# A change to a kernel

A Trainium2 kernel in raw Bass. Each change is traced through the code before it is run; then its result is given, and at the end why.

## The inputs

From the reference program:

~~~python
kernel_name = 'mk_conv_preact_d1_conv_nhwc256_de0d3d'
~~~

The reference program's inputs, by name, type and shape:

~~~text
x: float32 [4, 64, 64, 256]
L0_conv_coarse: float32 [4, 32, 32, 256]
L0_conv_attend_w: float32 [256, 256]
L0_conv_select_w: float32 [256, 256]
L0_conv_offset_w: float32 [512, 512]
L0_conv_om_w: float32 [3, 3, 512, 216]
L0_conv_om_b: float32 [216]
L0_conv_dcn_w: float32 [3, 3, 256, 256]
L0_conv_dcn_b: float32 [256]
~~~

## The kernel

This version passes the check below. Parts that the changes do not touch are left out, as marked.

~~~python
import concourse.bass as bass
from concourse import mybir
from contextlib import ExitStack
B, H, W, C = 4, 64, 64, 256
HC = H // 2
NG, NK = 8, 9
GK = NG * NK
NOM = 3 * GK
OMC = NOM // 2
CH = C // 128
HP = H + 2
CP = HC + 2
WIN = 8
WQ = WIN * WIN
LIMIT = 5.0
PADLO = 3
NWIN = 5
PADC = 42
SB = 8
NS = B * SB
ST = H * B // 4
SI = H // 4
# ... lines 23 to 34 left out
NT = 9
UNITS = 4
GH = NG // 2
def pad_rows(e, coarse, cpad, padded):
    hi = PADLO + HC
    for b in range(B):
        e.dma_start(cpad[b, PADLO:hi, PADLO:hi, :], coarse[b]).then_inc(padded, 16)
    for edge, rows in ((coarse[:, 0:1], cpad[:, 0:PADLO]), (coarse[:, HC - 1:HC], cpad[:, hi:PADC])):
        e.dma_start(rows[:, :, PADLO:hi, :].rearrange("b y x c -> b y (x c)"),
                    edge.rearrange("b y x c -> b y (x c)").broadcast_to([B, rows.shape[1], HC * C])).then_inc(padded, 16)
def pad_columns(e, cpad, rows_padded, padded):
    hi = PADLO + HC
    e.wait_ge(rows_padded, 16 * (B + 2))
    rows = cpad.rearrange("b y x c -> (b y) x c")
    for src, first, end in ((PADLO, 0, PADLO), (hi - 1, hi, PADC)):
        e.dma_start(rows[:, first:end, :], rows[:, src:src + 1, :].broadcast_to([B * PADC, end - first, C])
                    ).then_inc(padded, 16)
def statistics_and_weights(nc, x, attend_w, om_w, offset_w, ident_d, gmean_d, wf, wc, scale, shift):
    NT = 4
    NBUF = 4
    with ExitStack() as ctx:
        sb = lambda name, shape, dt=f32: ctx.enter_context(nc.sbuf_tensor(name, shape, dt))
        sem = lambda name: ctx.enter_context(nc.semaphore(name))
        ident = sb("ident0", [128, 128])
# ... lines 59 to 62 left out
        omw = sb("omw", [128, NK, NT, NOM])
# ... lines 64 to 69 left out
        bank = lambda name: ctx.enter_context(nc.psum_tensor(name, [128, 512], f32))
        wps = [bank(f"wps{i}") for i in range(2)]
        xps = [bank(f"xps{i}") for i in range(4)]
        small = bank("small")
        consts, w_loaded, omw_loaded = sem("consts"), sem("w_loaded"), sem("omw_loaded")
        x_loaded = [sem(f"x_loaded{i}") for i in range(NBUF)]
        turned, turned_out, merged, merged_out, w_hi = (
            sem(n) for n in ("turned", "turned_out", "merged", "merged_out", "w_hi"))
        row_sums = sem("row_sums")
        x_turned, counted = sem("x_turned"), sem("counted")
        chain, gm_done, gv_done, sd_done, att_done, gate_done = (
            sem(n) for n in ("chain", "gm_done", "gv_done", "sd_done", "att_done", "gate_done"))
# ... lines 82 to 88 stand in the diff
        FIRST_MID = len(products)
        products += [(h, mid[:, j - 1, dx], 0.5, [w_[:, h, j, dx] for w_ in wf])
                     for j in (1, 2) for h in range(CH) for dx in range(3)]
        PER = -(-len(products) // (NS // NBUF - 1))
        @block.sync
        def _(sp):
            sp.dma_start(ident[:], ident_d).then_inc(w_loaded, 16)
            sp.dma_start(ow[:], offset_w.rearrange("(i p) m -> p i m", p=128)).then_inc(w_loaded, 16)
            for n in range(NBUF):
                sp.dma_start(chunk[n][:], x_v[n]).then_inc(x_loaded[n], 16)
            sp.dma_start(omw[:], om_w.rearrange("u v (m p) o -> p (u v) m o", p=128)).then_inc(omw_loaded, 16)
            sp.dma_start(gmean[:], gmean_d).then_inc(consts, 16)
            sp.dma_start(att[:], attend_w.rearrange("(h p) f -> p h f", p=128)).then_inc(consts, 16)
# ... lines 102 to 106 left out
        def turn_weights(pe):
            pe.wait_ge(w_loaded, 32)
            for m in range(NT):
# ... lines 110 to 114 left out
                last.then_inc(turned, 1)
        def merge(pe, n):
# ... lines 117 to 119 left out
            rows, taps, _, _ = products[n]
# ... lines 121 to 130 left out
        def _(pe):
# ... lines 132 to 162 left out
        def _(act):
# ... lines 164 to 168 left out
        def _(pool):
            row = lambda dy: omw[:, 3 * dy:3 * dy + 3]
# ... lines 171 to 177 left out
        def _(dve):
            def count(g):
                for h in range(CH):
                    dve.wait_ge(x_turned, 2 * g + h + 1)
                    nc.vector.bn_stats(st[:, h, g // SB, g % SB, :], xps[2 * (g % 2) + h][:]).then_inc(counted, 1)
            def split(n):
                _, _, factor, parts = products[n]
                dve.wait_ge(merged, n + 1)
                made = wps[n % 2][:, 0:NOM]
                nc.vector.tensor_scalar(parts[0], made, factor, None, ALU.mult).then_inc(w_hi, 1)
                dve.wait_ge(w_hi, n + 1)
                nc.vector.scalar_tensor_tensor(out=parts[1], in0=made, scalar=factor, in1=parts[0].bitcast(f32),
                                               op0=ALU.mult, op1=ALU.subtract).then_inc(merged_out, 1)
            for m in range(NT):
                dve.wait_ge(turned, m + 1)
# ... lines 193 to 201 left out
            def link(ins, n):
                ins.then_inc(chain, 1)
# ... lines 204 to 215 left out
            link(nc.vector.tensor_scalar(flat(var), small[:, 8:16], GN_EPS, None, ALU.add), 6)
            dve.wait_ge(sd_done, 1)
            link(nc.vector.reciprocal(rstd[:], sd[:]), 7)
            link(nc.vector.tensor_tensor(mfine[:], dev[:], rstd[:], ALU.mult), 8)
            dve.wait_ge(gate_done, 1)
            link(nc.vector.scalar_tensor_tensor(out=flat(scale), in0=flat(gate), scalar=1.0, in1=flat(rstd),
                                                op0=ALU.add, op1=ALU.mult), 9)
            link(nc.vector.scalar_tensor_tensor(out=flat(shift), in0=flat(mg), scalar=-1.0, in1=flat(scale),
# ... lines 224 to 236 stand in the diff
        r = sb("r", [128, CH, 512])
# ... lines 238 to 264 stand in the diff
            end = c + NG
            if c // OMC == (end - 1) // OMC:
                return [(c, 0, NG)]
            return [(c, 0, OMC - c), (OMC, OMC - c, end - OMC)]
        def stored_before(b, n):
            own = (n - n % 2) // 2
            return 16 * (STORES * b + 8 * own + (3 if n % 2 == 0 and own else 0))
        def product(j):
            return conv[j // 2][0:OMC, 256 * (j % 2):256 * (j % 2) + 256]
        def w(e, sm, v):
            if not isinstance(v, int) or v > 0:
# ... lines 276 to 281 stand in the diff
            batch(0)
            between()
            with e.Fori(1, B - 1) as b:
                batch(b)
            batch(B - 1)
        block = ctx.enter_context(nc.Block())
        @block.sync
# ... lines 289 to 298 stand in the diff
                    at, step = (2 * k + t, 2 * NK) if t < 2 else (2 * GK + k, NK)
                    for c, first, m in bias_pieces(TAPC * k + NG * t):
                        src = bass.AP(tensor=om_b.tensor, offset=at + step * first, ap=[[step, m], [1, 1]])
                        sp.dma_start(omb[c % OMC:c % OMC + m, c // OMC:c // OMC + 1], src).then_inc(s["biased"], 16)
            def store_offsets(b, n):
                i = n % 2
                if known(b * SB + n):
                    w(sp, "omT_done", 2 * (b * SB + n + 1))
                    image = om_d[bass.ds(b, 1)].rearrange("o c y x -> (o c) y x")
                    def put(channels, y, x, part, o, own_rows, own_cols):
                        sp.dma_start(image[channels, y, x], omT[i][part, o, own_rows, own_cols]).then_inc(om_stored[i], 16)
                    def at(k, m=1):
                        c = TAPC * k
                        return slice(c, c + TAPC * m), slice(c % OMC, c % OMC + TAPC * m), c // OMC
                    rows, everything = slice(1 + 8 * n, 9 + 8 * n), slice(0, 8)
                    first, last = slice(0, 1), slice(W - 1, W)
# ... lines 315 to 317 left out
                    with nc.allow_non_contiguous_dma(reason="edge columns"):
# ... lines 319 to 322 left out
                        if n in (0, SB - 1):
                            own, beyond = (slice(0, 1), slice(0, 1)) if n == 0 else (slice(7, 8), slice(H + 1, H + 2))
                            here, there = (0, 6) if n == 0 else (6, 0)
                            src, dst = at(here, 3), at(there, 3)
                            put(dst[0], beyond, slice(1, W + 1), src[1], src[2], own, slice(0, W))
                            west, east = at(here), at(here + 2)
                            put(at(there + 2)[0], beyond, left, west[1], west[2], own, first)
                            put(at(there)[0], beyond, right, east[1], east[2], own, last)
            def batch(b):
                for n in range(SB):
# ... lines 333 to 341 stand in the diff
            for i in range(2):
                sp.wait_ge(om_stored[i], 16 * B * STORES)
        @block.tensor
        def _(pe):
            def turn_x(g, i):
                if known(g):
                    pe.wait_ge(x_ready[i % 2], 8 * (g - i % 2) + 16)
                    for h in range(CH):
                        w(pe, "r_done", 2 * (g - 1) + h + 1)
                        for t in range(4):
# ... lines 352 to 364 stand in the diff
                    w(pe, "xn_done", g + 1)
                    for fo in range(CH):
                        for h in range(CH):
                            last = nc.tensor.matmul(cal[fo][:], sel[:, h, 128 * fo:128 * fo + 128], xn[:, h, :],
# ... lines 369 to 389 stand in the diff
                for j in range(4):
                    k = 0
                    for wp, ip in PARTS:
                        for h in range(CH):
                            for dx in range(3):
                                last = nc.tensor.matmul(product(j), wf[wp][:, h, j, dx, OMC * o:OMC * (o + 1)],
                                                        fine[i % 2][ip][:, j, h, :, dx:dx + W],
                                                        start=(k == 0), stop=(k == 17))
# ... lines 398 to 435 stand in the diff
                        w(act, "x_turned", 2 * g + h + 1)
                        w(act, "r_done", 2 * (g - 1) + h + 1)
                        nc.scalar.copy(xs[:, h, :], cal[h][:]).then_inc(s["xs_done"], 1)
            def keep_slab(g, i):
                if known(g):
                    w(act, "mixed", 4 * (g - 1))
                    for fo in range(CH):
                        w(act, "cal_done", 2 * g + fo + 1)
                        nc.scalar.copy(slab[i % 2][:, fo, 1:9, 1:W + 1],
                                       cal[fo][:].rearrange("p (y x) -> p y x", y=8)).then_inc(s["slab_done"], 1)
            def keep_fine(g, i):
                if known(g):
                    w(act, "conv_done", 2 * (g - 1))
# ... lines 449 to 493 stand in the diff
                    pool.dma_start(r_d.rearrange("(h p) x -> p h x", p=128)[:, :, bass.ds(RPAD + 512 * g, 512)], r[:]
                                   ).then_inc(r_stored, 16)
            store_r(0, 0)
            store_r(1, 1)
            def batch(b):
                for n in range(SB):
                    g = b * SB + n
                    store_r(g + 2, n + 2)
            loop(pool, batch)
            pool.wait_ge(r_stored, 16 * NS)
        @block.vector
        def _(dve):
            def normalise(g, i, b):
                if known(g):
                    w(dve, "xs_done", 2 * (g + 1))
                    for h in range(CH):
# ... lines 510 to 545 stand in the diff
                    for fo in range(CH):
                        w(dve, "slab_done", 2 * g + fo + 1)
                        nc.vector.tensor_tensor(r[:, fo, :], cal[fo][:], xs[:, fo, :], ALU.add).then_inc(s["r_done"], 1)
            def halo(g, i):
                if known(g):
                    n = i % SB
                    own, before = slab[i % 2], slab[(i - 1) % 2]
                    if n == 0:
                        last = nc.vector.memset(own[:, :, 0, :], 0.0)
# ... lines 555 to 559 left out
                    last.then_inc(s["halo_done"], 1)
            def mix_rows(g, i):
                if known(g):
# ... lines 563 to 565 left out
                    def second_part(j):
                        w(dve, "fine_hi", 4 * g + j + 1)
                        nc.vector.tensor_tensor(fine[i % 2][1][:, j], mix[j % 2][:], fine[i % 2][0][:, j].bitcast(f32),
                                                ALU.subtract).then_inc(s["fine_lo"], 1)
                    for j, (a, op, b2) in enumerate(operands):
                        w(dve, "fine_lo", 4 * g + j - 1)
                        nc.vector.tensor_tensor(mix[j % 2][:], d(a), d(b2), op).then_inc(s["mixed"], 1)
                        if j > 0:
                            second_part(j - 1)
                    second_part(3)
            def rows_before(n):
                p = 4 * n % NRING
                return ((0, p, 1), (1, p, 3)) if n == 0 else ((0, NRING - 1, 1), (1, 0, 3)) if p == 0 else ((0, p - 1, 4),)
            def rows_after(n):
# ... lines 580 to 590 stand in the diff
                         ((0, 3.0, before), (0, 1.0, before)),
                         ((1, 1.0, before), (1, 1.0, after)),
                         ((2, 1.0, after), (2, 3.0, after)))
                for k, pair in enumerate(terms):
                    w(dve, "part_term", TERMS * g + k)
                    for t, (dy, factor, rows) in enumerate(pair):
                        for at, place, m in rows:
                            add_to = pr(t, at, m) if k > 0 else zr((0, 2)[t], place, m)
                            last = nc.vector.scalar_tensor_tensor(out=pr(t, at, m), in0=zr(dy, place, m), scalar=factor,
                                                                  in1=add_to, op0=ALU.mult, op1=ALU.add)
                    last.then_inc(s["part_term"], 1)
                w(dve, "part_term", TERMS * (g + 1))
                if n in (0, SB - 1):
# ... lines 604 to 609 stand in the diff
                    nc.vector.tensor_reduce(ext[:, :, bass.ds(g, 1)], omT[i % 2][:].rearrange("p o y x -> p o (y x)"),
# ... lines 611 to 648 stand in the diff
                    mix_rows(g + 1, n + 1)
                    normalise(g + 3, n + 3, b + (n + 3) // SB)
                    farthest(g - 1, n - 1)
                    add_products(b, n, 1)
            loop(dve, batch)
            farthest(NS - 1, SB - 1)
# ... lines 655 to 661 stand in the diff
            dve.wait_ge(s["flagged"], 3)
            nc.vector.tensor_scalar(flag[:], worst[:], LIMIT, None, ALU.is_gt).then_inc(s["flagged"], 1)
def sample_and_project(nc, cpad, om_d, r_d, dcn_w, dcn_b, ident_d, coords_d, flag, out):
    ctx = ExitStack()
    with ctx:
        sb = lambda name, shape, dt=f32: ctx.enter_context(nc.sbuf_tensor(name, shape, dt))
        sem = lambda name: ctx.enter_context(nc.semaphore(name))
        ident = sb("ident2", [128, 128])
# ... lines 670 to 673 left out
        bias = sb("bias", [128, CH])
# ... lines 675 to 678 left out
        lo = sb("lo", [128, 2, 2, GK])
        hi = om[:].rearrange("p x c -> p (x c)")[:, 0:4 * GK].rearrange("p (t x k) -> p t x k", t=2, x=2)
# ... lines 681 to 695 left out
        bank = lambda name: ctx.enter_context(nc.psum_tensor(name, [128, 512], f32))
        tb = [bank(f"tb{i}") for i in range(2)]
# ... lines 698 to 700 left out
        consts, tabled, const_set = (sem(n) for n in ("consts2", "tabled", "const_set"))
        wd_loaded = [sem(f"wd_loaded{h}") for h in range(CH)]
# ... lines 703 to 711 left out
        def keep_tables(dve):
            at = 0
            for table, rows in ((base_y, ST), (ctr_y, ST), (base_x, 2), (ctr_x, 2), (ctr_all, NWIN)):
                flat = table[:].rearrange("p a b -> p (a b)")
# ... lines 716 to 733 left out
        def load_offsets(e, s, shifted, signal):
            at = (s // SI) * ((NOM * HP - SI * 4) * HP) + s * (4 * HP)
            if not isinstance(at, int):
                at = e.snap(at)
            for k in range(NK):
                dy, dx = (k // 3 - 1, k % 3 - 1) if shifted else (0, 0)
                c = TAPC * (k % 5)
                for hx in range(2):
                    src = bass.AP(tensor=om_d.tensor,
# ... lines 743 to 798 left out
        PER = 3 * GH
        def tap_products(q, b, d, u):
            shape = [128, PER, WIN, WIN]
            first = GK // 2 * u + PER * d
# ... lines 803 to 810 left out
        def copy_batch(e, half, i, b):
            dst, src = wtT[half][:, 4 * i:4 * i + 4, :], tb[b][:].rearrange("p (i c) -> p i c", i=4)
            return nc.scalar.copy(dst, src) if e == "act" else nc.vector.tensor_copy(dst, src)
        THIRDS = ((0, 3), (3, 6), (6, 8))
# ... lines 815 to 817 left out
        def sample_blocks(half, v, window):
            for j in range(*THIRDS[v]):
                at = 4 * (j - THIRDS[v][0])
                for u in range(2):
                    for c in range(GH):
                        part = slice(WQ * u, WQ * (u + 1))
# ... lines 824 to 830 left out
        def turn_result(q, m):
            for c2 in range(-(-m // 128)):
                for fo in range(CH):
                    n, at = min(128, m), 256 * c2 + 128 * fo
# ... lines 835 to 840 left out
        def fast():
# ... lines 842 to 845 left out
            BASED, CLEARED = 16, 5
            FIRST_RUNS_AT, THIRD_RUN_AT = 1, 4
            def w(e, name, v):
                wait(e, sems[name], v)
            def h(e, name, v):
                hold(e, sems[name], v)
            def known(v, least, end):
                return not isinstance(v, int) or least <= v < end
# ... lines 854 to 997 left out
                g.memset(val[:, :, 0:3, 0:2, 1:W + 1], 0.0).then_inc(sems["cleared"], 1)
                g.memset(val[:, :, 3:6, 1, 1:W + 1], 0.0).then_inc(sems["cleared"], 1)
                for side_col in (0, W + 1):
                    g.memset(val[:, :, :, :, side_col], 0.0).then_inc(sems["cleared"], 1)
                g.memset(rt[:], 0.0).then_inc(sems["cleared"], 1)
# ... lines 1003 to 1110 left out
                            tap_products(2 * p + hx, hx, d, u).then_inc(sems["products"], 1)
# ... lines 1112 to 1171 left out
            def pe_fast(pe):
                todo = [(dy, half, dx, fo) for dy in (2, 1, 0) for half in range(CH) for dx in range(3) for fo in range(CH)]
                EACH = len(todo) // 2
# ... lines 1175 to 1232 left out
                            turn_result(p, m).then_inc(sems["turned"], 1)
# ... lines 1234 to 1247 left out
            def w(e, name, v):
                wait(e, sems[name], v)
# ... lines 1250 to 1308 left out
                                        tap_products(0, 0, d, u).then_inc(sems["products"], 1)
# ... lines 1310 to 1354 left out
                    turn_result(0, 256).then_inc(sems["turned"], 1)
# ... lines 1356 to 1389 left out
def conv_preact(nc, x, coarse, attend_w, select_w, offset_w, om_w, om_b, dcn_w, dcn_b, ident, gmean, coords, out):
    cpad = nc.dram_tensor("cpad", [B, PADC, PADC, C], f32, kind="Internal").ap()
    om_d = nc.dram_tensor("om_d", [B, NOM, HP, HP], f32, kind="Internal").ap()
    r_d = nc.dram_tensor("r_d", [CH * 128, RPAD + NPX], f32, kind="Internal").ap()
    with nc.sbuf_tensor("flag", [1, 1], i32) as flag:
        with ExitStack() as ctx:
            wf, wc = ([ctx.enter_context(nc.sbuf_tensor(f"{name}{q}", [128, CH, rows, 3, NOM], f32r)) for q in range(2)]
# ... lines 1397 to 1433 left out
~~~

## The check

Each version is built for the chip and then run in the instruction-level simulator with its race detector on. The run must end, and the outputs must be finite and agree with the reference within bounds. A version can fail by a data race, a semaphore race, a deadlock, NaN or inf, wrong values, a read of memory that it has not written, or a refusal by the build. The simulator fills memory that was never written with NaN and refuses most reads of bytes that still belong to an earlier tile.

## Change 1, to the kernel above

~~~diff
--- before.py
+++ after.py
@@ -82,7 +82,7 @@
         block = ctx.enter_context(nc.Block())
         x_v = x.rearrange("b h w c -> (b h w) c").rearrange("(n t p) c -> n p t c", p=128, t=4)
         flat = lambda t: t[:].rearrange("p h b -> p (h b)")
-        products = [(CH + h, omw[:, 3 * dy + dx], 0.5, [w_[:, h, dy, dx] for w_ in wc])
+        products = [(CH + h, omw[:, 3 * dy + dx], 0.125, [w_[:, h, dy, dx] for w_ in wc])
                     for h in range(CH) for dy in range(3) for dx in range(3)]
         products += [(h, omw[:, 6 * (j // 3) + dx], 1.0, [w_[:, h, j, dx] for w_ in wf])
                      for j in (0, 3) for h in range(CH) for dx in range(3)]
@@ -224,13 +224,15 @@
                                                 op0=ALU.mult, op1=ALU.mult), 10)
 def offsets_and_calibration(nc, x, coarse, select_w, om_b, ident_d, cpad, wf, wc, scale, shift, om_d, r_d, flag):
     NRING, TERMS = 16, 5
+    VW = W + 4
+    NU = B * HC // 8
     with ExitStack() as ctx:
         sb = lambda name, shape, dt=f32: ctx.enter_context(nc.sbuf_tensor(name, shape, dt))
         sem = lambda name: ctx.enter_context(nc.semaphore(name))
         ident = sb("ident1", [128, 128])
         sel = sb("sel", [128, CH, C])
         omb = sb("omb", [OMC, 2])
-        omb4 = sb("omb4", [OMC, 2])
+        omb32 = sb("omb32", [OMC, 2])
         chunk = [sb(f"xchunk{i}", [128, 4, C]) for i in range(2)]
         xs = sb("xs", [128, CH, 512])
         xn = sb("xn", [128, CH, 512])
@@ -238,27 +240,32 @@
         slab = [sb(f"slab{i}", [128, CH, 10, HP]) for i in range(2)]
         mix = [sb(f"mix{i}", [128, CH, 4, HP]) for i in range(2)]
         fine = [[sb(f"fine{i}_{q}", [128, 4, CH, 4, HP], f32r) for q in range(2)] for i in range(2)]
-        cs = [sb(f"cs{i}", [128, C]) for i in range(2)]
-        cT = sb("cT", [128, CH, 4, CP])
-        ux = sb("ux", [128, CH, 4, W])
-        up = [[sb(f"up{i}_{q}", [128, CH, 4, HP], f32r) for q in range(2)] for i in range(2)]
-        z = sb("z", [OMC, 3, 2, NRING, W])
-        part = sb("part", [OMC, 2, 2, 4, W])
+        cs = sb("cs", [128, 2, C])
+        cT = [[sb(f"cT{i}_{q}", [128, CH, 8, CP + 2], f32r) for q in range(2)] for i in range(2)]
+        z = sb("z", [OMC, 3, 2, NRING, VW])
+        rim = sb("rim", [OMC, 6, 2, B * HC + 1])
+        part = sb("part", [OMC, 2, 2, 4, VW])
         omT = [sb(f"omT{i}", [OMC, 2, 8, W]) for i in range(2)]
         ext = sb("ext", [OMC, 2, NS])
         far = sb("far", [OMC, 2])
         row = sb("row", [1, NOM])
         worst = sb("worst", [1, 1])
         bank = lambda name: ctx.enter_context(nc.psum_tensor(name, [128, 512], f32))
-        conv, zb, cal, tb = ([bank(f"{n}{i}") for i in range(2)] for n in ("conv", "zb", "cal", "turned"))
+        conv, cal = ([bank(f"{n}{i}") for i in range(2)] for n in ("conv", "cal"))
+        zb = [bank(f"zb{i}") for i in range(3)]
+        tb = bank("turned")
         names = ("consts cleared quartered rows_padded padded x_turned xs_done xn_done cal_done slab_done r_done "
-                 "halo_done mixed fine_hi fine_lo c_turned cT_done cT_edged ux_near ux_done up_hi_done up_done z_done "
-                 "z_out part_term edged conv_done conv_added omT_done ext_done flag_T flagged biased").split()
+                 "halo_done mixed fine_hi fine_lo c_turned c_hi c_lo rim_loaded rim_turned rim_hi rim_lo z_done "
+                 "z_out fixed part_term edged smoothed conv_done conv_added omT_done ext_done flag_T flagged "
+                 "biased").split()
         s = {n: sem(n) for n in names}
-        x_ready, c_ready, om_stored = ([sem(f"{n}{i}") for i in range(2)] for n in ("x_ready", "c_ready", "om_stored"))
-        r_stored = sem("r_stored")
+        x_ready, om_stored = ([sem(f"{n}{i}") for i in range(2)] for n in ("x_ready", "om_stored"))
+        r_stored, c_ready = sem("r_stored"), sem("c_ready")
         x_v = x.rearrange("b h w c -> (b h w) c").rearrange("(n t p) c -> n p t c", p=128, t=4)
-        c_v = coarse.rearrange("b h w c -> (b h w) c").rearrange("(n p) c -> n p c", p=128)
+        c_px = coarse.rearrange("b h w c -> (b h w) c")
+        rim_raw = mix[1][:].rearrange("p h y x -> p (h y x)")[:, 0:2 * C].rearrange("p (e c) -> p e c", e=2)
+        rim_c = [fine[1][q][:].rearrange("p j h y x -> p (j h y x)")[:, 0:2 * C].rearrange("p (h e n) -> p h e n", h=CH, e=2)
+                 for q in range(2)]
         BEHIND = 4
         STORES = SB // 2 * 8 + 3
         def bias_pieces(c):
@@ -276,6 +283,11 @@
                 e.wait_ge(s[sm] if isinstance(sm, str) else sm, v)
         def known(g):
             return not isinstance(g, int) or 0 <= g < NS
+        def unit_known(u):
+            return not isinstance(u, int) or 0 <= u < NU
+        def unit_rows(i):
+            return ((0, 1, 8),) if i % 2 == 0 else ((0, 9, 7), (7, 0, 1))
+        RIMS, GROUPS, CLEARED = 12, 12, 7
         def upto(g):
             return min(g, NS) if isinstance(g, int) else g
         def loop(e, batch, between=lambda: None):
@@ -289,10 +301,20 @@
         def _(sp):
             def load(g, i):
                 sp.dma_start(chunk[i][:], x_v[bass.ds(g, 1)].rearrange("o p t c -> (o p) t c")).then_inc(x_ready[i], 16)
-                sp.dma_start(cs[i][:], c_v[bass.ds(g, 1)].rearrange("o p c -> (o p) c")).then_inc(c_ready[i], 16)
+            def load_coarse(u):
+                if unit_known(u):
+                    w(sp, "c_turned", u + 1)
+                    first = HC * (8 * u + 1)
+                    for t in range(2):
+                        m = 96 if t == 1 and isinstance(u, int) and u == NU - 1 else 128
+                        sp.dma_start(cs[0:m, t], c_px[bass.ds(first + 128 * t, m)]).then_inc(c_ready, 16)
+            sp.dma_start(cs[0:HC, 0], c_px[0:HC]).then_inc(c_ready, 16)
+            sp.dma_start(ident[:], ident_d).then_inc(s["consts"], 16)
+            columns = coarse.rearrange("b h w c -> (b h) w c")
+            for e in range(2):
+                sp.dma_start(rim_raw[:, e], columns[:, (HC - 1) * e]).then_inc(s["rim_loaded"], 16)
             load(0, 0)
             load(1, 1)
-            sp.dma_start(ident[:], ident_d).then_inc(s["consts"], 16)
             sp.dma_start(sel[:], select_w.rearrange("(h p) f -> p h f", p=128)).then_inc(s["consts"], 16)
             with nc.allow_non_contiguous_dma(reason="216 bias values, once"):
                 for k, t in ((k, t) for k in range(NK) for t in range(3)):
@@ -333,9 +355,11 @@
                     g = b * SB + n
                     if known(g + 2):
                         w(sp, "x_turned", 2 * (g + 1))
-                        w(sp, "c_turned", g + 1)
                         load(g + 2, n % 2)
+                    if n % 2 == 0:
+                        load_coarse(b * (SB // 2) + n // 2 + 1)
                     store_offsets(b + (n - BEHIND) // SB, (n - BEHIND) % SB)
+            load_coarse(0)
             loop(sp, batch)
             for n in range(BEHIND):
                 store_offsets(B - 1, SB - BEHIND + n)
@@ -352,13 +376,27 @@
                             last = nc.tensor.transpose(cal[h][:, 128 * t:128 * t + 128],
                                                        chunk[i % 2][:, t, 128 * h:128 * h + 128], ident[:])
                         last.then_inc(s["x_turned"], 1)
-            def turn_coarse(g, i):
-                if known(g):
-                    pe.wait_ge(c_ready[i % 2], 8 * (g - i % 2) + 16)
-                    w(pe, "cT_done", g)
+            def turn_first_row():
+                pe.wait_ge(c_ready, 16)
+                for h in range(CH):
+                    last = nc.tensor.transpose(tb[:, 256 * h:256 * h + HC], cs[0:HC, 0, 128 * h:128 * h + 128],
+                                               ident[0:HC, 0:HC])
+                last.then_inc(s["c_turned"], 1)
+            def turn_rims():
+                w(pe, "rim_loaded", 32)
+                for h in range(CH):
+                    for e in range(2):
+                        last = nc.tensor.transpose(zb[0][:, 256 * h + 128 * e:256 * h + 128 * e + 128],
+                                                   rim_raw[:, e, 128 * h:128 * h + 128], ident[:])
+                last.then_inc(s["rim_turned"], 1)
+            def turn_coarse(u):
+                if unit_known(u):
+                    pe.wait_ge(c_ready, 32 * u + 48)
+                    w(pe, "c_lo", u + 1)
                     for h in range(CH):
-                        last = nc.tensor.transpose(tb[0][:, 128 * h:128 * h + 128],
-                                                   cs[i % 2][:, 128 * h:128 * h + 128], ident[:])
+                        for t in range(2):
+                            last = nc.tensor.transpose(tb[:, 256 * h + 128 * t:256 * h + 128 * t + 128],
+                                                       cs[:, t, 128 * h:128 * h + 128], ident[:])
                     last.then_inc(s["c_turned"], 1)
             def calibrate(g, i):
                 if known(g):
@@ -369,21 +407,37 @@
                                                     start=(h == 0), stop=(h == CH - 1))
                         last.then_inc(s["cal_done"], 1)
             PARTS = ((0, 0), (0, 1), (1, 0))
-            def coarse_products(g, i, o):
-                if known(g):
-                    w(pe, "up_done", g + 1)
-                    for dy in range(3):
-                        q = 3 * o + dy
-                        w(pe, "z_out", 6 * g + q - 1)
-                        k = 0
-                        for wp, ip in PARTS:
-                            for h in range(CH):
-                                for dx in range(3):
-                                    last = nc.tensor.matmul(
-                                        zb[q % 2][0:OMC, 0:256], wc[wp][:, h, dy, dx, OMC * o:OMC * (o + 1)],
-                                        up[i % 2][ip][:, h, :, dx:dx + W], start=(k == 0), stop=(k == 17))
-                                    k += 1
-                        last.then_inc(s["z_done"], 1)
+            ODD, EVEN = (0, 2), (1,)
+            def rim_products():
+                w(pe, "rim_lo", 1)
+                for q, (o, dy, e) in enumerate((o, dy, e) for o in range(2) for dy in range(3) for e in range(2)):
+                    w(pe, "z_out", q - 1)
+                    pairs = [(wp, ip, h) for wp, ip in PARTS for h in range(CH)]
+                    for wp, ip, h in pairs:
+                        last = nc.tensor.matmul(zb[1 + q % 2][0:OMC, 0:128], wc[wp][:, h, dy, 2 * e, OMC * o:OMC * (o + 1)],
+                                                rim_c[ip][:, h, e], start=((wp, ip, h) == pairs[0]),
+                                                stop=((wp, ip, h) == pairs[-1]))
+                    last.then_inc(s["z_done"], 1)
+            def coarse_group(u, i, o, dy):
+                m = 1 if isinstance(u, int) and u < 0 else 8
+                for t, taps in enumerate((ODD, EVEN)):
+                    q = 6 * o + 2 * dy + t
+                    cols = CP
+                    bank = zb[q % 3]
+                    w(pe, "z_out", RIMS + GROUPS * (u + 1) + q - 2)
+                    terms = [(wp, ip, h, dx) for wp, ip in PARTS for h in range(CH) for dx in taps]
+                    for k, (wp, ip, h, dx) in enumerate(terms):
+                        first = dx // 2 if t == 0 else 0
+                        last = nc.tensor.matmul(bank[0:OMC, 0:m * cols].rearrange("p (y x) -> p y x", y=m),
+                                                wc[wp][:, h, dy, dx, OMC * o:OMC * (o + 1)],
+                                                cT[i % 2][ip][:, h, 0:m, first:first + cols],
+                                                start=(k == 0), stop=(k == len(terms) - 1))
+                    last.then_inc(s["z_done"], 1)
+            def coarse_groups(u, i, o, dys):
+                if unit_known(u):
+                    w(pe, "c_lo", u + 2)
+                    for dy in dys:
+                        coarse_group(u, i, o, dy)
             def convolve(g, i, o):
                 w(pe, "fine_lo", 4 * (g + 1))
                 w(pe, "omT_done", 2 * g + o)
@@ -398,38 +452,45 @@
                                 k += 1
                 last.then_inc(s["conv_done"], 1)
             pe.wait_ge(s["consts"], 16 * 2)
-            pe.wait_ge(s["cleared"], 6)
+            pe.wait_ge(s["cleared"], CLEARED)
+            turn_first_row()
+            turn_rims()
             turn_x(0, 0)
-            turn_coarse(0, 0)
             calibrate(0, 0)
             turn_x(1, 1)
-            turn_coarse(1, 1)
-            coarse_products(0, 0, 0)
+            rim_products()
+            w(pe, "c_lo", 1)
             calibrate(1, 1)
-            coarse_products(0, 0, 1)
+            for o in range(2):
+                for dy in range(3):
+                    coarse_group(-1, 1, o, dy)
+                if o == 0:
+                    turn_coarse(0)
             turn_x(2, 2)
-            turn_coarse(2, 2)
             for o in range(2):
-                coarse_products(1, 1, o)
+                coarse_groups(0, 0, o, range(3))
+            turn_coarse(1)
             def batch(b):
                 for n in range(SB):
                     g = b * SB + n
-                    turn_coarse(g + 3, n + 3)
+                    unit, i = b * (SB // 2) + n // 2 + 1, n // 2 + 1
+                    if n % 2 == 1:
+                        turn_coarse(unit + 1)
                     calibrate(g + 2, n + 2)
                     convolve(g, n, 0)
-                    coarse_products(g + 2, n + 2, 0)
+                    coarse_groups(unit, i, n % 2, range(0, 2))
                     turn_x(g + 3, n + 3)
                     convolve(g, n, 1)
-                    coarse_products(g + 2, n + 2, 1)
+                    coarse_groups(unit, i, n % 2, range(2, 3))
             loop(pe, batch)
             pe.wait_ge(s["flagged"], 1)
             for o in range(2):
-                last = nc.tensor.transpose(tb[0][0:1, OMC * o:OMC * (o + 1)], far[:, o:o + 1], ident[0:OMC, 0:OMC])
+                last = nc.tensor.transpose(tb[0:1, OMC * o:OMC * (o + 1)], far[:, o:o + 1], ident[0:OMC, 0:OMC])
             last.then_inc(s["flag_T"], 1)
         @block.scalar
         def _(act):
             act.wait_ge(s["biased"], 16 * (3 * NK + 1))
-            nc.scalar.mul(omb4[:], omb[:], 0.25).then_inc(s["quartered"], 1)
+            nc.scalar.mul(omb32[:], omb[:], 1.0 / 32).then_inc(s["quartered"], 1)
             def keep_x(g, i):
                 if known(g):
                     for h in range(CH):
@@ -449,45 +510,84 @@
                     for j in range(4):
                         w(act, "mixed", 4 * g + j + 1)
                         nc.scalar.copy(fine[i % 2][0][:, j], mix[j % 2][:]).then_inc(s["fine_hi"], 1)
-            def keep_z(g, i, o):
-                if known(g):
-                    w(act, "part_term", TERMS * (g - 2))
-                    for dy in range(3):
-                        q = 3 * o + dy
-                        w(act, "z_done", 6 * g + q + 1)
-                        dst = z[:, dy, o, 4 * (i % 4):4 * (i % 4) + 4, :].rearrange("p y x -> p (y x)")
+            def split_rims():
+                w(act, "rim_turned", 1)
+                nc.scalar.mul(rim_c[0].rearrange("p h e n -> p (h e n)"), zb[0][:], -4.0).then_inc(s["rim_hi"], 1)
+            def keep_rims():
+                for q in range(RIMS):
+                    w(act, "z_done", q + 1)
+                    nc.scalar.copy(rim[:, 2 * (q // 2 % 3) + q // 6, q % 2, 0:B * HC], zb[1 + q % 2][0:OMC, 0:128]).then_inc(s["z_out"], 1)
+            def split_coarse(u, i):
+                if unit_known(u) or u == -1:
+                    m = 1 if isinstance(u, int) and u < 0 else 8
+                    src = tb[:].rearrange("p (h y x) -> p h y x", h=CH, y=8)[:, :, 0:m]
+                    w(act, "c_turned", u + 2)
+                    w(act, "z_done", RIMS + GROUPS * u if not isinstance(u, int) or u > 0 else 0)
+                    hi = cT[i % 2][0][:, :, 0:m]
+                    nc.scalar.copy(hi[:, :, :, 1:HC + 1], src).then_inc(s["c_hi"], 1)
+                    nc.scalar.copy(hi[:, :, :, 0:CP:CP - 1], src[:, :, :, 0:HC:HC - 1]).then_inc(s["c_hi"], 1)
+            def keep_group(u, i, o, dy):
+                rows = ((0, 0, 1),) if isinstance(u, int) and u < 0 else unit_rows(i)
+                m = sum(r[2] for r in rows)
+                for t in range(2):
+                    q = 6 * o + 2 * dy + t
+                    cols = CP
+                    w(act, "z_done", RIMS + GROUPS * (u + 1) + q + 1)
+                    made = zb[q % 3][0:OMC, 0:m * cols].rearrange("p (y x) -> p y x", y=m)
+                    for first, place, k in rows:
+                        dst = z[:, dy, o, place:place + k, 1 - t:1 - t + 2 * cols - 1:2]
+                        src = made[:, first:first + k]
                         if dy == 1:
-                            ins = nc.scalar.activation(dst, zb[q % 2][0:OMC, 0:256], ACT.Identity, bias=omb4[:, o:o + 1])
+                            ins = nc.scalar.activation(dst, src, ACT.Identity, bias=omb32[:, o:o + 1])
                         else:
-                            ins = nc.scalar.copy(dst, zb[q % 2][0:OMC, 0:256])
-                        ins.then_inc(s["z_out"], 1)
-            act.wait_ge(s["cleared"], 6)
+                            ins = nc.scalar.copy(dst, src)
+                    ins.then_inc(s["z_out"], 1)
+            def keep_groups(u, i, o, dys, read=0, edged=0):
+                if unit_known(u):
+                    w(act, "part_term", TERMS * read)
+                    w(act, "edged", edged)
+                    for dy in dys:
+                        keep_group(u, i, o, dy)
+            act.wait_ge(s["cleared"], CLEARED)
             act.wait_ge(s["quartered"], 1)
+            split_coarse(-1, 1)
+            split_rims()
             keep_x(0, 0)
             keep_slab(0, 0)
             keep_x(1, 1)
-            keep_z(0, 0, 0)
+            keep_rims()
             keep_slab(1, 1)
-            keep_z(0, 0, 1)
+            for o in range(2):
+                for dy in range(3):
+                    keep_group(-1, 1, o, dy)
+                if o == 0:
+                    split_coarse(0, 0)
             keep_x(2, 2)
             pad_rows(act, coarse, cpad, s["rows_padded"])
             keep_fine(0, 0)
             for o in range(2):
-                keep_z(1, 1, o)
+                keep_groups(0, 0, o, range(3))
+            split_coarse(1, 1)
             def batch(b):
                 for n in range(SB):
                     g = b * SB + n
+                    unit, i = b * (SB // 2) + n // 2 + 1, n // 2 + 1
+                    if n % 2 == 1:
+                        split_coarse(unit + 1, i + 1)
                     keep_slab(g + 2, n + 2)
-                    keep_z(g + 2, n + 2, 0)
+                    keep_groups(unit, i, n % 2, range(0, 2), g - n % 2 + 1, 2 * b + 1 if n == 0 else 0)
                     keep_x(g + 3, n + 3)
                     keep_fine(g + 1, n + 1)
-                    keep_z(g + 2, n + 2, 1)
+                    keep_groups(unit, i, n % 2, range(2, 3))
             loop(act, batch, lambda: pad_columns(act, cpad, s["rows_padded"], s["padded"]))
             act.wait_ge(s["padded"], 16 * 2)
         @block.gpsimd
         def _(pool):
-            for t in slab + [t for pair in up for t in pair]:
-                nc.gpsimd.memset(t[:].bitcast(f32), 0.0).then_inc(s["cleared"], 1)
+            for t in slab:
+                nc.gpsimd.memset(t[:], 0.0).then_inc(s["cleared"], 1)
+            for t in cT[0] + cT[1]:
+                nc.gpsimd.memset(t[:, :, :, CP:CP + 2].bitcast(f32), 0.0).then_inc(s["cleared"], 1)
+            nc.gpsimd.memset(rim[:, :, :, B * HC], 0.0).then_inc(s["cleared"], 1)
             def store_r(g, i):
                 if known(g):
                     w(pool, "r_done", 2 * (g + 1))
@@ -510,36 +610,31 @@
                         last = nc.vector.tensor_scalar(xn[:, h, :], xs[:, h, :], scale[:, h, bass.ds(b, 1)],
                                                        shift[:, h, bass.ds(b, 1)], ALU.mult, ALU.add)
                     last.then_inc(s["xn_done"], 1)
-            def upsample_columns(g, i):
-                if known(g):
-                    w(dve, "c_turned", g + 1)
-                    w(dve, "ux_done", g)
-                    nc.vector.tensor_copy(cT[:, :, :, 1:HC + 1],
-                                          tb[0][:, 0:256].rearrange("p (h y x) -> p h y x", h=CH, y=4)
-                                          ).then_inc(s["cT_done"], 1)
-                    w(dve, "cT_done", g + 1)
-                    rows = cT[:].rearrange("p h y x -> p (h y) x")
-                    nc.vector.tensor_copy(rows[:, :, 0:1], rows[:, :, 1:2])
-                    nc.vector.tensor_copy(rows[:, :, CP - 1:CP], rows[:, :, CP - 2:CP - 1]).then_inc(s["cT_edged"], 1)
-                    uxv = ux[:].rearrange("p h y (x t) -> p (h y) t x", t=2)
-                    w(dve, "up_done", g)
-                    for t in range(2):
-                        last = nc.vector.tensor_scalar(uxv[:, :, t, :], rows[:, :, 1:HC + 1], 0.75, None, ALU.mult)
-                    last.then_inc(s["ux_near"], 1)
-                    w(dve, "ux_near", g + 1)
-                    w(dve, "cT_edged", g + 1)
-                    for t in range(2):
-                        last = nc.vector.scalar_tensor_tensor(out=uxv[:, :, t, :], in0=rows[:, :, 2 * t:2 * t + HC], scalar=0.25,
-                                                              in1=uxv[:, :, t, :], op0=ALU.mult, op1=ALU.add)
-                    last.then_inc(s["ux_done"], 1)
-                    w(dve, "ux_done", g + 1)
-                    w(dve, "z_done", 6 * (g - 1))
-                    inner = lambda t: t[:].rearrange("p h y x -> p (h y) x")[:, :, 1:W + 1]
-                    hi, lo = up[i % 2]
-                    src = ux[:].rearrange("p h y x -> p (h y) x")
-                    nc.vector.tensor_copy(inner(hi), src).then_inc(s["up_hi_done"], 1)
-                    w(dve, "up_hi_done", g + 1)
-                    nc.vector.tensor_tensor(inner(lo), src, inner(hi).bitcast(f32), ALU.subtract).then_inc(s["up_done"], 1)
+            def rest_of_rims():
+                w(dve, "rim_hi", 1)
+                flat = lambda q: rim_c[q].rearrange("p h e n -> p (h e n)")
+                nc.vector.scalar_tensor_tensor(out=flat(1), in0=zb[0][:], scalar=-4.0, in1=flat(0).bitcast(f32),
+                                               op0=ALU.mult, op1=ALU.subtract).then_inc(s["rim_lo"], 1)
+            def rest_of_coarse(u, i):
+                if unit_known(u) or u == -1:
+                    m = 1 if isinstance(u, int) and u < 0 else 8
+                    src = tb[:].rearrange("p (h y x) -> p h y x", h=CH, y=8)[:, :, 0:m]
+                    hi, lo = (t[:, :, 0:m] for t in cT[i % 2])
+                    w(dve, "c_hi", 2 * (u + 2))
+                    w(dve, "z_done", RIMS + GROUPS * u if not isinstance(u, int) or u > 0 else 0)
+                    for to, at in ((slice(1, HC + 1), slice(0, HC)), (slice(0, CP, CP - 1), slice(0, HC, HC - 1))):
+                        last = nc.vector.tensor_tensor(lo[:, :, :, to], src[:, :, :, at], hi[:, :, :, to].bitcast(f32),
+                                                       ALU.subtract)
+                    last.then_inc(s["c_lo"], 1)
+            def fix_rims(u, i):
+                w(dve, "z_out", RIMS + GROUPS * (u + 2))
+                rows = ((0, 0, 1),) if isinstance(u, int) and u < 0 else unit_rows(i)
+                at = 8 * u + 1 if not isinstance(u, int) or u >= 0 else 0
+                for first, place, k in rows:
+                    ends = z[:].rearrange("p d o y x -> p (d o) y x")[:, :, place:place + k, 0:W + 3:W + 2]
+                    own = rim[:, :, :, bass.ds(at + first, k)].rearrange("p q e y -> p q y e")
+                    last = nc.vector.tensor_tensor(ends, ends, own, ALU.add)
+                last.then_inc(s["fixed"], 1)
             def add_x(g, i):
                 if known(g):
                     w(dve, r_stored, 16 * g)
@@ -580,11 +675,12 @@
                 p = 4 * n % NRING
                 return ((0, p + 1, 3), (3, p + 3, 1)) if n == SB - 1 else \
                     ((0, p + 1, 3), (3, 0, 1)) if p == NRING - 4 else ((0, p + 1, 4),)
-            def upsample_rows(g, n):
+            def upsample_rows(b, n):
+                g = b * SB + n
                 here, before, after = ((0, 4 * n % NRING, 4),), rows_before(n), rows_after(n)
                 zr = lambda dy, at, k: z[:, dy, :, at:at + k, :].rearrange("p o y x -> p o (y x)")
                 pr = lambda t, at, k: part[:, t, :, at:at + k, :].rearrange("p o y x -> p o (y x)")
-                w(dve, "z_out", 6 * upto(g + 2))
+                w(dve, "fixed", b * (SB // 2) + n // 2 + 2)
                 w(dve, "omT_done", 2 * g)
                 terms = (((1, 3.0, here), (1, 3.0, here)),
                          ((2, 3.0, here), (0, 3.0, here)),
@@ -604,6 +700,18 @@
                     t, dy, at, place = (0, 0, 0, 0) if n == 0 else (1, 2, 3, NRING - 1)
                     nc.vector.scalar_tensor_tensor(out=pr(t, at, 1), in0=zr(dy, place, 1), scalar=-4.0, in1=pr(t, at, 1),
                                                    op0=ALU.mult, op1=ALU.add).then_inc(s["edged"], 1)
+            def smooth_columns(b, n):
+                g = b * SB + n
+                w(dve, "part_term", TERMS * (g + 1))
+                if n in (0, SB - 1):
+                    w(dve, "edged", 2 * b + (1 if n == 0 else 2))
+                rows = part[:].rearrange("p t o y x -> p (t o y) x")
+                for k in range(3):
+                    if k:
+                        w(dve, "smoothed", 3 * g + k)
+                    m = W + 2 - k
+                    nc.vector.tensor_tensor(rows[:, :, 0:m], rows[:, :, 0:m], rows[:, :, 1:m + 1], ALU.add
+                                            ).then_inc(s["smoothed"], 1)
             def farthest(g, i):
                 if known(g):
                     w(dve, "omT_done", 2 * (g + 1))
@@ -611,38 +719,44 @@
                                             axis=AX.X, op=ALU.max, apply_absolute_value=True).then_inc(s["ext_done"], 1)
             def add_products(b, n, o):
                 g = b * SB + n
-                even, odd = (part[:, t, o].rearrange("p y x -> p (y x)") for t in range(2))
+                even, odd = (part[:, t, o, :, 0:W] for t in range(2))
+                made = lambda j: product(j).rearrange("p (y x) -> p y x", y=4)
                 w(dve, "conv_done", 2 * g + o + 1)
-                w(dve, "part_term", TERMS * (g + 1))
-                if n in (0, SB - 1):
-                    w(dve, "edged", 2 * b + (1 if n == 0 else 2))
-                nc.vector.tensor_tensor(even, even, product(0), ALU.add)
-                nc.vector.tensor_tensor(odd, odd, product(1), ALU.add).then_inc(s["conv_added"], 1)
+                w(dve, "smoothed", 3 * (g + 1))
+                nc.vector.tensor_tensor(even, even, made(0), ALU.add)
+                nc.vector.tensor_tensor(odd, odd, made(1), ALU.add).then_inc(s["conv_added"], 1)
                 w(dve, "conv_added", 4 * g + 2 * o + 1)
-                nc.vector.tensor_tensor(even, even, product(1), ALU.add)
-                nc.vector.tensor_tensor(odd, odd, product(2), ALU.subtract).then_inc(s["conv_added"], 1)
+                nc.vector.tensor_tensor(even, even, made(1), ALU.add)
+                nc.vector.tensor_tensor(odd, odd, made(2), ALU.subtract).then_inc(s["conv_added"], 1)
                 w(dve, "conv_added", 4 * g + 2 * o + 2)
                 w(dve, om_stored[n % 2], stored_before(b, n))
                 w(dve, "ext_done", g - 1)
                 for t, j, op in ((0, 2, ALU.add), (1, 3, ALU.subtract)):
                     last = nc.vector.tensor_tensor(
-                        omT[n % 2][:, o].rearrange("p (y t) x -> p t y x", t=2)[:, t], part[:, t, o],
-                        product(j).rearrange("p (y x) -> p y x", y=4), op)
+                        omT[n % 2][:, o].rearrange("p (y t) x -> p t y x", t=2)[:, t], (even, odd)[t], made(j), op)
                 last.then_inc(s["omT_done"], 1)
-            dve.wait_ge(s["cleared"], 6)
+            dve.wait_ge(s["cleared"], CLEARED)
+            rest_of_coarse(-1, 1)
+            rest_of_rims()
             for g in range(2):
                 normalise(g, g, 0)
-                upsample_columns(g, g)
                 add_x(g, g)
                 halo(g, g)
+            rest_of_coarse(0, 0)
+            fix_rims(-1, 1)
             normalise(2, 2, 0)
+            w(dve, "rim_turned", 1)
             mix_rows(0, 0)
-            upsample_columns(2, 2)
+            rest_of_coarse(1, 1)
             def batch(b):
                 for n in range(SB):
                     g = b * SB + n
-                    upsample_rows(g, n)
-                    upsample_columns(g + 3, n + 3)
+                    if n % 2 == 0:
+                        fix_rims(b * (SB // 2) + n // 2, n // 2)
+                    upsample_rows(b, n)
+                    smooth_columns(b, n)
+                    if n % 2 == 1:
+                        rest_of_coarse(b * (SB // 2) + (n + 3) // 2, (n + 3) // 2)
                     add_x(g + 2, n + 2)
                     halo(g + 2, n + 2)
                     add_products(b, n, 0)
@@ -655,7 +769,7 @@
             dve.wait_ge(s["ext_done"], NS)
             nc.vector.tensor_reduce(far[:], ext[:], axis=AX.X, op=ALU.max).then_inc(s["flagged"], 1)
             dve.wait_ge(s["flag_T"], 1)
-            nc.vector.tensor_copy(row[:], tb[0][0:1, 0:NOM]).then_inc(s["flagged"], 1)
+            nc.vector.tensor_copy(row[:], tb[0:1, 0:NOM]).then_inc(s["flagged"], 1)
             dve.wait_ge(s["flagged"], 2)
             nc.vector.tensor_reduce(worst[:], row[:].rearrange("p (k c) -> p k c", k=NK)[:, :, 0:2 * NG], axis=AX.XY, op=ALU.max
                                     ).then_inc(s["flagged"], 1)
~~~

### Trace

**Step 1. The diff in order.**
- `products`: the `wc` factor goes from 0.5 to 0.125.
- Constants and tiles: `VW` = 68, `NU` = 16. `omb32` replaces `omb4`. `cs` becomes one tile. `cT` becomes four f32r tiles 36 wide. `ux` and `up` go. `z` and `part` widen to 68, and `rim` is new.
- Banks: `conv` 2, `cal` 2, `zb` 3, `tb` 1. New semaphores and a single `c_ready`. Aliases `rim_raw` in `mix[1]` and `rim_c` in `fine[1]`.
- Sync: coarse loads by 8-row unit, plus a first row and rim columns.
- Tensor: `turn_first_row`, `turn_rims`, `rim_products`, `coarse_group`.
- Scalar: `split_rims`, `keep_rims`, `split_coarse`, `keep_group`.
- Pool: seven clears.
- Vector: `rest_of_rims`, `rest_of_coarse`, `fix_rims`, `smooth_columns`, and strided `add_products`.

**Step 2. Arithmetic of columns.** Is convolving before upsampling the same? Let S[2m] = cT[m] and odd S = 0. The EVEN group gives v[2m] = w1·cT[m]. The ODD group gives v[2m+1] = w0·cT[m] + w2·cT[m+1]. Three passes of adding a neighbour give weights 1,3,3,1. Upsampled x=0 is cT[0] + 3cT[1], and x=1 is 3cT[1] + cT[2], which is four times the old 0.25/0.75 mix. The factor 0.125 supplies that quarter. The bias sums to 8/32 = 1/4, as before.

**Step 3. Edges.** The convolution needs zero beyond the image, but v gives w0·4c0 at x=-1. Only output 0 uses v[0], and `0:W + 3:W + 2` selects columns 0 and 66. The rim is tap `2 * e` times -4·c, so it cancels this, and likewise on the right with w2·c31. Smoothing pass 0 reads up to column 66, so column 67 is never needed. The vertical -4 correction reads fixed rows and stays linear.

**Step 4. Shapes.** Destination slices are 1:68:2 and 0:67:2, 34 each. Matmul output is 8·34 = 272 floats, inside a bank. `first`=1 reads cT columns 1..34. Column 34 is cleared by Pool, and 0..33 are written by the two copies. `rim` index 2·(q//2%3)+q//6 equals 2dy+o, matching "(d o)". `mix[1]` has 528 floats and `fine[1]` 2112, each enough for 512.

**Step 5. Space and banks.** PSUM is 2+2+3+1 = 8 banks. SBUF growth is 8128+1536+6192+256-2048-8448 = 5616 bytes. The visible tiles, with `wf` taken at 4 rows and `wc` at 3, come to about 201,500 bytes against about 212,800, so the margin exceeds 5 KiB.

**Step 6. Coarse loads.** `c_ready` is 16 after the first row and 32u+48 after unit u, which is what `turn_coarse` waits for. Could a partial pair pass the wait? Load u waits `c_turned` ≥ u+1, so load u+1 cannot start until unit u is turned. The Trainium skill's DMA page warns about two DMAs sharing one count; here each wait is for the full sum. The last unit: first = 32·121 = 3872, then 4000 with m=96 ends at 4096. Partitions 96..127 keep old finite data, which feeds only row 128.

**Step 7. `tb` and `cT`.** PE rewrites `tb` after `c_lo` ≥ u+1. `c_lo` follows `c_hi` 2(u+2), so both readers are finished and never read together. Writing cT[u%2] needs unit u-2 multiplied: `z_done` ≥ 12+12u, exactly the end of unit u-2. Unit 0 needs none. Unit 1 waits 24, the end of unit -1.

**Step 8. `zb` rotation.** Rim q uses bank 1+q%2 and waits `z_out` ≥ q-1, releasing q-2. Unit -1, q=0 takes bank 0, whose readers ended before `rim_lo`. q=1 waits 11, releasing rim 10 in bank 1. q=2 waits 12, releasing rim 11. Later groups wait base+q-2, which releases q-3, and 12 is a multiple of 3, so the rotation continues over units.

**Step 9. Ring `z`.** Unit 0 fills places 1..8; unit 1 fills 9..15 and 0. At even g, unit g/2+1 writes rows 4g+9..4g+16 over rows 4g-7..4g. Tile g reads from row 4g-1. Is the wait late enough? `read` = g+1 gives `part_term` ≥ 5(g+1), so tile g is read. At n=0 the edge correction reads place 0, and `2 * b + 1` on `edged` covers it. Place 15, read at n=7, is next overwritten at the following n=0 behind a larger `edged` value. Odd g waits 5g, the same threshold as its even partner. Tile g needs row 4g+4; `fixed` ≥ 4b+n//2+2 means unit g//2 is fixed, enough for both parities.

**Step 10. Aliases.** Who may overwrite `mix[1]`? `mix_rows(0)`, after `w(dve, "rim_turned", 1)`. `fine[1]` is next written by ACT after `keep_rims` waited `z_done` 12, and by DVE after `z_out` ≥ 24. Both follow the rim matmuls.

**Step 11. Clears and rim 128.** 2 slabs + 4 cT + 1 rim = 7 = `CLEARED`, waited on PE, ACT and DVE. Unit 15 reads rim index 128 for its nonexistent row, and that column was cleared.

**Step 12. Prologue progress.** PE: first row, rims, x0, calibrate 0, x1, rim products. ACT reaches `keep_rims` after `keep_x(1)`, which needs `add_x(0)`; DVE gets there from `slab_done`. PE then calibrates 1, which releases `keep_slab(1)`, then the unit -1 groups. `turn_coarse(0)` stands between the halves on PE, as `split_coarse(0)` does on ACT. DVE `fix_rims(-1)` needs 24 and gets it. `mix_rows(0)` pairs with `keep_fine(0)`, then ACT keeps unit 0 and splits unit 1. SP's `load_coarse(0)` waits only for the first transpose, and its own inputs are already issued.

**Step 13. Steady state and end.** At g odd, PE turns unit+1, loaded by SP at g+1, whose load waits need only `turn_x(g+1)` from PE iteration g-2. ACT splits it, and DVE's (n+3)//2 names the same unit (n=1: 2, n=7: 5). ACT's wait on `part_term` 5(g+1) needs DVE's `upsample_rows(g)`, which needs unit g//2, made earlier. In batch 3, unit 16 is skipped on all engines, and no DVE wait asks for it. The flag transpose into `tb` follows `flagged` 1, after the last `c_lo`.

**Step 14. Vector operands.** `smooth_columns` writes column i while reading i and i+1. fp32 `tensor_tensor` has no two-port mode, so the stream runs ascending, and each pass waits `smoothed` 3g+k. `fix_rims` uses three free dims 6×k×2 on both sides. The `lo` subtraction has one PSUM input. f32r tiles are written by copy, mul or subtract into f32r, and the padding by a bitcast memset, as `up` was.

**Step 15. Weighing.** No fault was found. The riskiest access is ACT overwriting ring places while DVE reads them, closed by `keep_groups(unit, i, n % 2, range(0, 2), g - n % 2 + 1, 2 * b + 1 if n == 0 else 0)`. Remaining doubt rests in the left-out lines of `mix_rows` and `halo`. The forecast is a pass.

Verdict before the run: it passes the check (chance of passing: 85 in 100).

### Result

The version passed the check. It also gave the right result on a Trainium2 chip.

## Why change 1 passed

A near version deadlocked:

~~~text
DeadlockException: Deadlock detected!
simulate(): machine quiescent with 46 timeline(s) still parked — deadlock:
  core 0 I-1302: parked on SemWait { wait: SyncWait { sync_type: semaphore, id: 136, ant_name: Some("c_turned"), wait_mode: sem_ge_imm, wait_value: Some(5), wait_reg: None }, receive_overhead_ns: 0 }
  core 0 I-3031: parked on SemWait { wait: SyncWait { sync_type: semaphore, id: 151, ant_name: Some("omT_done"), wait_mode: sem_ge_imm, wait_value: Some(5), wait_reg: None }, receive_overhead_ns: 29 }
~~~

From that version to this one:

~~~diff
--- before.py
+++ after.py
@@ -358,8 +358,7 @@
                         load(g + 2, n % 2)
                     if n % 2 == 0:
-                        load_coarse(b * (SB // 2) + n // 2 + 2)
+                        load_coarse(b * (SB // 2) + n // 2 + 1)
                     store_offsets(b + (n - BEHIND) // SB, (n - BEHIND) % SB)
             load_coarse(0)
-            load_coarse(1)
             loop(sp, batch)
             for n in range(BEHIND):
@@ -518,5 +517,5 @@
                 for q in range(RIMS):
                     w(act, "z_done", q + 1)
-                    nc.scalar.copy(rim[:, q // 2, q % 2, 0:B * HC], zb[1 + q % 2][0:OMC, 0:128]).then_inc(s["z_out"], 1)
+                    nc.scalar.copy(rim[:, 2 * (q // 2 % 3) + q // 6, q % 2, 0:B * HC], zb[1 + q % 2][0:OMC, 0:128]).then_inc(s["z_out"], 1)
             def split_coarse(u, i):
                 if unit_known(u) or u == -1:
~~~

The riskiest place is the depth of coarse prefetch on the sync queue. At g = 4 SP runs `load_coarse` and only then `store_offsets` for tile 0. The passing line asks for unit 3 and waits `c_turned` ≥ 4, which is unit 2, turned on PE at g = 1. SP then reaches the stores.

The near version asked for unit 4 there and waited `c_turned` ≥ 5, which is unit 3. PE turns unit 3 at g = 3, after `convolve(2, ·, 1)`, which waits `omT_done` ≥ 5. That value is tile 2's first half. DVE writes it only after `stored_before(0, 2)` = 16·(8+3) = 176 on `om_stored[0]`, that is after tile 0's eleven stores, which SP has not yet issued. The ring is SP, PE, DVE, SP.

The message prints both waits, `c_turned` 5 and `omT_done` 5. That DVE is parked on `om_stored` is likely; it is not printed. The rule comes from the code: each engine's stream issues in order, so a blocking wait must not need work queued behind it.

The near version's `rim[:, q // 2, ...]` order disagrees with the "(d o)" order of `z`. Its numeric effect was not run.

The trace in hindsight. The deciding step is 13, which finds the right load iteration but not the whole dependence. Step 13 is false at "whose load waits need only turn_x(g+1)". SP's `load_coarse` at g+1 also waits `c_turned` ≥ (g+3)/2 + 1, the turn of unit (g+1)/2 at PE g-2. SP must also first pass tile g-4's stores, which wait on `omT_done`. The trace never followed the ring through `om_stored`. Step 14 is also loose at "each pass waits `smoothed` 3g+k": under `if k:` only passes 1 and 2 wait on `smoothed`, and pass 0 waits on `part_term` and, at the edge tiles, on `edged`.

The other counts hold on recount: 5616 bytes of growth, `z_out` 11 and 12, `fixed` up to 17, and the `rim` index in step 4. The result settles, for the simulator and for the chip run, the doubt of step 15 about the left-out `mix_rows` and `halo` lines.

To carry over. When a change moves prefetch loads on a queue that also issues stores, take each load's wait at a given trip and check that the work it needs does not depend, through any other engine, on a store queued after it.
